# Reordering the projection steps and moving side work between scan groups on the tensor, scalar and vector engines

A Trainium2 kernel in raw Bass, reviewed for correctness before it was run.

## The reference

~~~python
import numpy as np
import jax
import jax.numpy as jnp
def _softmax(x, axis=-1):
    return jax.nn.softmax(x, axis=axis)
def _gelu(x):
    return jax.nn.gelu(x, approximate=True)
def _silu(x):
    return jax.nn.silu(x)
def _sigmoid(x):
    return jax.nn.sigmoid(x)
def _layernorm(x, axis=-1, eps=1e-05):
    m = jnp.mean(x, axis=axis, keepdims=True)
    v = jnp.var(x, axis=axis, keepdims=True)
    return (x - m) / jnp.sqrt(v + eps)
def _scatter_add(tgt, idx, src, axis=0):
    return tgt.at[idx].add(src)
def _segment_sum(src, seg, n):
    return jax.ops.segment_sum(src, seg, n)
kernel_name = 'mk_seq_postln_d1_jaxref_r8_6f9bcb'
def setup_inputs(seed: int=0):
    np.random.seed(seed)
    _w = jnp.asarray
    def _L0_attn_setup():
        import jax, jax.numpy as jnp
        import numpy as np
        from jax import lax
        B_SZ, L, D_INNER, D_STATE, DT_RANK = (2, 256, 256, 16, 64)
        key = jax.random.key(seed)
        k = jax.random.split(key, 6)
        x = jax.random.normal(k[0], (B_SZ, L, D_INNER), dtype=jnp.float32)
        A = jnp.tile(jnp.arange(1, D_STATE + 1, dtype=jnp.float32)[None, :], (D_INNER, 1))
        A_log = jnp.log(A)
        D = jnp.ones((D_INNER,), dtype=jnp.float32)
        dt_init_std = DT_RANK ** (-0.5)
        W_x = jax.random.normal(k[1], (DT_RANK + 2 * D_STATE, D_INNER), dtype=jnp.float32) * D_INNER ** (-0.5)
        W_dt = jax.random.uniform(k[2], (D_INNER, DT_RANK), dtype=jnp.float32, minval=-dt_init_std, maxval=dt_init_std)
        dt = jnp.exp(jax.random.uniform(k[3], (D_INNER,), dtype=jnp.float32) * (np.log(0.1) - np.log(0.001)) + np.log(0.001))
        dt = jnp.clip(dt, 0.001, None)
        b_dt = dt + jnp.log(-jnp.expm1(-dt))
        return {'x': x, 'A_log': A_log, 'D': D, 'W_x': W_x, 'W_dt': W_dt, 'b_dt': b_dt}
    _L0_attn_in = _L0_attn_setup()
    def _L0_ffn_setup():
        import jax, jax.numpy as jnp
        import numpy as np
        B, S, H = (4, 256, 256)
        INTER = 512
        E = 8
        TOPK = 2
        SHARED_I = INTER * 2
        def moe_forward(hidden_states, router_w, w1, w2, w_gate, w_up, w_down):
            b, s, h = hidden_states.shape
            x = hidden_states.reshape(-1, h)
            T = x.shape[0]
            logits = x @ router_w
            top_logits, top_indices = jax.lax.top_k(logits, TOPK)
            scores = jax.nn.softmax(top_logits, axis=-1)
            flat_idx = top_indices.reshape(-1)
            sorted_pos = jnp.argsort(flat_idx, stable=True)
            permuted = x[sorted_pos // TOPK]
            expert_ids = flat_idx[sorted_pos]
            out = jnp.zeros((T * TOPK, h), x.dtype)
            for e in range(E):
                mask = (expert_ids == e)[:, None]
                f1 = permuted * mask @ w1[e]
                g, u = jnp.split(f1, 2, axis=-1)
                act = jax.nn.silu(g) * u
                out = out + jnp.where(mask, act @ w2[e], 0.0)
            unperm = jnp.zeros_like(out).at[sorted_pos].set(out)
            combined = (unperm.reshape(T, TOPK, h) * scores[..., None]).sum(axis=1)
            shared = jax.nn.silu(x @ w_gate) * (x @ w_up) @ w_down
            return (combined + shared).reshape(b, s, h)
        key = jax.random.key(seed)
        ks = jax.random.split(key, 7)
        s = 0.02
        return {'hidden_states': jax.random.normal(ks[0], (B, S, H), jnp.float32), 'router_w': jax.random.normal(ks[1], (H, E), jnp.float32) * s, 'w1': jax.random.normal(ks[2], (E, H, 2 * INTER), jnp.float32) * s, 'w2': jax.random.normal(ks[3], (E, INTER, H), jnp.float32) * s, 'w_gate': jax.random.normal(ks[4], (H, SHARED_I), jnp.float32) * s, 'w_up': jax.random.normal(ks[5], (H, SHARED_I), jnp.float32) * s, 'w_down': jax.random.normal(ks[6], (SHARED_I, H), jnp.float32) * s}
    _L0_ffn_in = _L0_ffn_setup()
    _d = {'L0_attn_x': _L0_attn_in['x'], 'L0_attn_A_log': _L0_attn_in['A_log'], 'L0_attn_D': _L0_attn_in['D'], 'L0_attn_W_x': _L0_attn_in['W_x'], 'L0_attn_W_dt': _L0_attn_in['W_dt'], 'L0_attn_b_dt': _L0_attn_in['b_dt'], 'L0_ffn_router_w': _L0_ffn_in['router_w'], 'L0_ffn_w1': _L0_ffn_in['w1'], 'L0_ffn_w2': _L0_ffn_in['w2'], 'L0_ffn_w_gate': _L0_ffn_in['w_gate'], 'L0_ffn_w_up': _L0_ffn_in['w_up'], 'L0_ffn_w_down': _L0_ffn_in['w_down']}
    _x0 = _d['L0_attn_x']
    _d['L0_attn_x'] = jax.random.normal(jax.random.fold_in(jax.random.key(seed), 1), (4, 512, 256), dtype=_x0.dtype)
    del _x0
    return _d
def reference(L0_attn_x, L0_attn_A_log, L0_attn_D, L0_attn_W_x, L0_attn_W_dt, L0_attn_b_dt, L0_ffn_router_w, L0_ffn_w1, L0_ffn_w2, L0_ffn_w_gate, L0_ffn_w_up, L0_ffn_w_down):
    def _L0_attn_ref(x, A_log, D, W_x, W_dt, b_dt):
        import jax, jax.numpy as jnp
        import numpy as np
        from jax import lax
        B_SZ, L, D_INNER, D_STATE, DT_RANK = (2, 256, 256, 16, 64)
        A = -jnp.exp(A_log)
        xp = jnp.einsum('bld,pd->blp', x, W_x)
        delta_p = xp[..., :DT_RANK]
        B_proj = xp[..., DT_RANK:DT_RANK + D_STATE]
        C_proj = xp[..., DT_RANK + D_STATE:]
        delta = jax.nn.softplus(jnp.einsum('blr,dr->bld', delta_p, W_dt) + b_dt)
        A_bar = jnp.exp(jnp.einsum('bld,dn->bldn', delta, A))
        Bx = jnp.einsum('bld,bln->bldn', delta, B_proj) * x[..., None]
        def step(h, inp):
            Ab_t, bx_t, c_t = inp
            h = Ab_t * h + bx_t
            y_t = jnp.einsum('bdn,bn->bd', h, c_t)
            return (h, y_t)
        h0 = jnp.zeros((x.shape[0], D_INNER, D_STATE), dtype=x.dtype)
        _, ys = lax.scan(step, h0, (A_bar.transpose(1, 0, 2, 3), Bx.transpose(1, 0, 2, 3), C_proj.transpose(1, 0, 2)))
        y = ys.transpose(1, 0, 2)
        return y + x * D
    def _L0_ffn_ref(hidden_states, router_w, w1, w2, w_gate, w_up, w_down):
        import jax, jax.numpy as jnp
        import numpy as np
        B, S, H = (4, 256, 256)
        INTER = 512
        E = 8
        TOPK = 2
        SHARED_I = INTER * 2
        def moe_forward(hidden_states, router_w, w1, w2, w_gate, w_up, w_down):
            b, s, h = hidden_states.shape
            x = hidden_states.reshape(-1, h)
            T = x.shape[0]
            logits = x @ router_w
            top_logits, top_indices = jax.lax.top_k(logits, TOPK)
            scores = jax.nn.softmax(top_logits, axis=-1)
            flat_idx = top_indices.reshape(-1)
            sorted_pos = jnp.argsort(flat_idx, stable=True)
            permuted = x[sorted_pos // TOPK]
            expert_ids = flat_idx[sorted_pos]
            out = jnp.zeros((T * TOPK, h), x.dtype)
            for e in range(E):
                mask = (expert_ids == e)[:, None]
                f1 = permuted * mask @ w1[e]
                g, u = jnp.split(f1, 2, axis=-1)
                act = jax.nn.silu(g) * u
                out = out + jnp.where(mask, act @ w2[e], 0.0)
            unperm = jnp.zeros_like(out).at[sorted_pos].set(out)
            combined = (unperm.reshape(T, TOPK, h) * scores[..., None]).sum(axis=1)
            shared = jax.nn.silu(x @ w_gate) * (x @ w_up) @ w_down
            return (combined + shared).reshape(b, s, h)
        return moe_forward(hidden_states, router_w, w1, w2, w_gate, w_up, w_down)
    x = L0_attn_x
    x = _layernorm(x + _L0_attn_ref(x, L0_attn_A_log, L0_attn_D, L0_attn_W_x, L0_attn_W_dt, L0_attn_b_dt), axis=-1)
    x = _layernorm(x + _L0_ffn_ref(x, L0_ffn_router_w, L0_ffn_w1, L0_ffn_w2, L0_ffn_w_gate, L0_ffn_w_up, L0_ffn_w_down), axis=-1)
    return x
_drawn_inputs = setup_inputs
def setup_inputs(seed=0):
    import zlib
    import numpy as np
    out = dict(_drawn_inputs(seed))
    spreads = {'L0_attn_D': (1.0, 0.2)}
    factors = {'L0_ffn_router_w': 3.848, 'L0_ffn_w1': 3.322, 'L0_ffn_w2': 3.325}
    for name, (base, spread) in spreads.items():
        noise = np.random.default_rng([zlib.crc32(name.encode()), seed]).standard_normal(out[name].shape)
        drawn = base * np.exp(spread * noise) if base else spread * noise
        out[name] = jnp.asarray(drawn.astype(out[name].dtype))
    for name, factor in factors.items():
        out[name] = (out[name] * factor).astype(out[name].dtype)
    return out
~~~

## The kernel before

This version passed the check below.

Parts that the change does not touch are left out, as marked.

~~~python
from contextlib import ExitStack
import numpy as np
import concourse.bass as bass
from concourse import mybir
P = 128
NB = 4
L = 512
T = NB * L
D = 256
DT = D // P
NS = 16
GC = P // NS
NG = D // GC
NQ = NG // 4
R = 64
TT = L // P
E = 8
INTER = 512
SI = 1024
NI = SI // P
NBLK = (2 * T) // P + E - 1
REGION = T
NLIST = E * REGION + P
TRASH = T
EPS = 1e-5
F32 = mybir.dt.float32
F32R = mybir.dt.float32r
BF16 = mybir.dt.bfloat16
I32 = mybir.dt.int32
ACT = mybir.ActivationFunctionType
ALU = mybir.AluOpType
AX = mybir.AxisListType.X
ds = bass.ds
PREP = ["dp", "B", "z0", "z1", "C"]
MIDDLE = (["back0", "back1", "logits", "g0", "u0", "g1", "u1", "g2", "u2", "ranks"]
          + [f"{w}{i}" for i in range(3, NI) for w in "gu"])
DOWN = ["down0", "down1"]
TURN = ["turn0", "turn1"]
ORDER = PREP + MIDDLE + DOWN + TURN
BANK = {n: k % 3 for k, n in enumerate(ORDER)}
FIRST, SECOND = range(0, 9), range(9, NG)
TENSOR_AT = {0: ["down0.0"], 2: ["down0.1"], 3: ["down0.2"], 4: ["down0.3"], 5: ["down1.0"],
             6: ["down1.1", "turn0", "turn1"], 7: ["down1.2"], 8: ["down1.3"],
             9: ["dp"], 10: ["B"], 11: ["z0", "z1"], 12: ["C"], 13: ["back0", "back1"], 15: ["logits", "g0"],
             16: ["u0"], 17: ["g1"], 18: ["u1"], 19: ["g2"], 20: ["u2", "ranks"], 21: ["g3"], 22: ["u3"],
             23: ["g4"], 24: ["u4"], 25: ["g5"], 26: ["u5"], 27: ["g6"], 28: ["u6"], 29: ["g7"], 30: ["u7"]}
SCALAR_AT = {9: ["turn0", "turn1"], 10: ["dp"], 11: ["B"], 12: ["z0", "z1"], 13: ["C", "log"],
             14: ["back0", "back1"], 16: ["g0"], 17: ["hi0"], 18: ["g1"], 19: ["hi1", "ex"], 20: ["g2"],
             22: ["g3"], 24: ["g4"], 26: ["g5"], 28: ["g6"], 30: ["g7"]}
VECTOR_AT = {4: ["down0"], 6: ["turn0", "turn1"], 8: ["down1"], 14: ["back0", "back1"], 15: ["logits", "delta"],
             16: ["first", "dx"], 17: ["u0"], 18: ["second", "lo0"], 19: ["u1"], 20: ["ex", "lo1"],
             21: ["u2", "ranks"], 23: ["u3"], 24: ["rows0"], 25: ["u4"], 26: ["rows1"], 27: ["u5"], 29: ["u6"],
             31: ["u7"]}
POOL_AT = {0: ["scatter4", "scatter5"], 1: ["scatter6", "scatter7"], 4: ["landed"], 7: ["turn0", "turn1"],
           18: ["g0"], 20: ["g1"], 22: ["g2"], 24: ["g3"], 26: ["g4"], 27: ["scatter0", "scatter1"],
           28: ["g5"], 29: ["scatter2", "scatter3"], 30: ["g6"], 31: ["g7"]}
SHARED_ACT = {22: 0, 24: 1, 26: 2, 28: 3}
SHARED_DVE = {23: 0, 25: 1, 27: 2, 29: 3}
LAST_QUAD_AT = 2
Y1_AT, Y0_AT = 2, 22
RT_STEPS = 30
PREP_STEPS = PREP + ["log", "delta", "dx", "hi0", "hi1", "lo0", "lo1"]
def side_steps(table, b, n):
    for name in table.get(n, ()):
        late = name.startswith("down") or name == "landed" or (name.startswith("scatter") and n in FIRST)
        m = b + (1 if name in PREP_STEPS else -2 if late else -1)
        if not isinstance(b, int) or 0 <= m < NB:
            yield m, name
def last_post(table):
    return [(n, name) for n in SECOND for name in table.get(n, ())
            if name not in PREP_STEPS and name not in TURN]
W1_EARLY = 8
SPLIT_AT = {"back1": [0], "ex": [1], **{f"g{i}": [i] for i in range(2, NI)}}
SPLIT_AFTER = {"back1": [0], "ex": [1], **{f"u{i}": [i] for i in range(2, NI)}}
W1_FREE = {8: "u7", 12: "down1"}
SCAN_ACT, SETUP_ACT, SCAN_DVE, SETUP_DVE = 4, 8, 6, 10
def in_bank(k, names):
    return sum(BANK[n] == k for n in names)
def uses(m, name):
    k = BANK[name]
    u = m + (-1 if name in PREP else 0 if name in TURN else 1)
    inside = not isinstance(u, int)
    prep, middle, turn = in_bank(k, PREP), in_bank(k, MIDDLE + DOWN), in_bank(k, TURN)
    if inside:
        before, there = (u + 1) * prep + (u - 1) * middle + u * turn, ORDER
    else:
        before = min(u + 1, NB) * prep + max(u - 1, 0) * middle + min(max(u, 0), NB) * turn
        there = ((PREP if u < NB - 1 else []) + (MIDDLE + DOWN if u > 0 else []) + (TURN if 0 <= u < NB else []))
    return before + in_bank(k, [n for n in ORDER[:ORDER.index(name)] if n in there]) + 1
PACK = [("wp", DT * R), ("wbc", 2 * DT * P), ("bdt", DT), ("dpar", DT), ("alog", NG), ("ysel", 4 * 32),
        ("ident", P), ("lower", 2 * P), ("rw", DT * E), ("rev", E), ("region", E), ("expert", E), ("block", NBLK)]
COL = {}
for _name, _n in PACK:
    COL[_name] = (sum(n for _, n in COL.values()) if COL else 0, _n)
NPACK = sum(n for _, n in PACK)
def program(nc, A, out):
    xn_d = nc.dram_tensor("xn_rows", [T + P, D], F32).ap()
    acc_d = nc.dram_tensor("acc_rows", [T + P, D], F32).ap()
    list_d = nc.dram_tensor("slot_list", [NLIST, 2], I32).ap()
    with ExitStack() as ctx:
        top = [(nc.sbuf_base + 63) // 64 * 64]
        def at(name, shape, dt=F32, offset=None):
            size = int(np.prod(shape[1:])) * (2 if dt == BF16 else 4)
            if offset is None:
                offset = top[0]
                top[0] += (size + 31) // 32 * 32
            return nc.alloc_sbuf_tensor_at(name, shape, dt, offset=offset)
        def sem(name):
            return ctx.enter_context(nc.semaphore(name))
        pk = at("pack", [P, NPACK])
        def col(name, rows=P):
            o, n = COL[name]
            return pk[0:rows, o:o + n]
        ident = col("ident")
        rev, region = col("rev"), col("region")
        lower = at("lower", [P, 2, P], BF16)
        tok = at("tok", [P, T // P], I32)
        bn = at("bn", [P, TT, 6])
        mv = at("mv", [P, TT, 2])
        ve = at("ve", [P, TT])
        mhalf = at("mhalf", [P, TT])
        rstd = at("rstd", [P, TT])
        nbias = at("nbias", [P, TT])
        offs = at("offs", [P, TT + 1, E])
        lst_rows = at("lst_rows", [P, 4, 2], I32)
        lst = at("lst", [P, 4, 2], I32)
        lg = at("lg", [P, TT, E])
        lg2 = at("lg2", [P, TT, E])
        eq = at("eq", [P, 2, TT, E])
        key = at("key", [P, 2, TT, E])
        oh = at("oh", [P, 2, TT, E])
        oh_b = at("oh_b", [P, TT, E], BF16)
        rk = at("rk", [P, TT, E])
        rk2 = at("rk2", [P, TT, E])
        pr = at("pr", [P, 2, TT, E])
        mx = at("mx", [P, 2, TT])
        kk = at("kk", [P, 2, TT])
        gap = at("gap", [P, TT])
        ex = at("ex", [P, TT])
        den = at("den", [P, TT])
        sc = at("sc", [P, 2, TT])
        posf = at("posf", [P, 2, TT])
        pos = at("pos", [P, 2, TT], I32)
        ent = at("ent", [P, 2, TT, 2], I32)
        rw = at("rw", [P, DT, 2, E], F32R)
        cnt = at("cnt", [1, 5, E])
        cnti = at("cnti", [1, 2, E], I32)
        btw = at("btw", [1, NBLK, E])
        btc = at("btc", [1, 8, NBLK])
        info = at("info", [1, 2, NBLK], I32)
        rT_offset = top[0]
        rT = at("rT", [P, DT, L])
        xn4 = at("xn4", [P, TT, D])
        xhi = at("xhi", [P, DT, L], F32R)
        xlo = at("xlo", [P, DT, L], F32R)
        wd = at("wd", [P, NI, D])
        th_offset = top[0]
        th = at("th", [P, 2, L])
        gh = at("gh", [P, 2, L])
        act_offset = top[0]
        act = at("act", [P, NI, L])
        wg_hi = at("wg_hi", [P, 2, DT, SI], F32R)
        wg_lo = at("wg_lo", [P, 2, DT, SI], F32R)
        sel_raw = at("sel_raw", [P, 8, P], F32, th_offset)
        wg_raw = at("wg_raw", [P, 2, DT, SI], F32, act_offset)
        epoch = top[0]
        xT = at("xT", [P, DT, T])
        hl = [at("hl_delta", [P, 2, 4, L], F32R), at("hl_dx", [P, 2, 4, L], F32R)]
        bc = at("bc", [P, 2, 2, L])
        rel = at("rel", [P, DT, L])
        lnt = at("lnt", [P, DT, L])
        hi = [at("hi_delta", [P, DT, L], F32R), at("hi_dx", [P, DT, L], F32R)]
        lo = [at("lo_delta", [P, DT, L], F32R), at("lo_dx", [P, DT, L], F32R)]
        dps = at("dps", [R, L])
        bx = at("bx", [P, 2, L])
        h = at("h", [P, 4, L])
        hc = at("hc", [P, 8, L])
        sel = at("sel", [P, 8, P], F32R)
        wdt = at("wdt", [R, D])
        aneg = at("aneg", [P, NG])
        dp1 = at("dp1", [P, DT])
        end_scan = top[0]
        assert end_scan <= nc.sbuf_usable_end, (end_scan, nc.sbuf_usable_end)
        w1_bytes = 2 * DT * 2 * INTER * 4
        w1_offset = epoch - E // 2 * w1_bytes
        assert w1_offset == th_offset - NI * D * 4
        w1 = at("w1", [P, E, 2, DT, 2 * INTER], F32R, w1_offset)
        top[0] = epoch + E // 2 * w1_bytes
        w2 = at("w2", [P, E, INTER // P, D])
        w1_raw = at("w1_raw", [P, 3, 2 * INTER])
        ab = at("ab", [P, 2, INTER])
        ob = at("ob", [P, 2, D])
        assert top[0] <= nc.sbuf_usable_end
        xb = at("xb", [P, 4, D], F32, rT_offset)
        sg = at("sg", [P, 2, INTER], F32, rT_offset + 4 * D * 4)
        xbT = at("xbT", [P, 2, 2, DT, P], F32R, rT_offset + 8 * D * 4)
        aT = at("aT", [P, 2, INTER], F32, rT_offset + 12 * D * 4)
        top[0] = w1_offset
        fin = at("fin", [P, NB, TT, D])
        fin_o = at("fin_o", [P, NB, TT, D])
        fin_bn = at("fin_bn", [P, NB * TT, 6])
        fin_mv = at("fin_mv", [P, NB * TT, 2])
        fin_ve = at("fin_ve", [P, NB * TT])
        fin_rs = at("fin_rs", [P, NB * TT])
        fin_nb = at("fin_nb", [P, NB * TT])
        fin_half = at("fin_half", [P, NB * TT])
        assert top[0] <= w1_offset + E * w1_bytes
        bank = [ctx.enter_context(nc.psum_tensor(f"bank{k}", [P, L], F32)) for k in range(8)]
        da, dxp, yp, work = bank[0:2], bank[2:4], bank[4], bank[5:8]
        gate_p, up_p = [bank[0], bank[2]], [bank[1], bank[3]]
        xt_p, at_p, out_p = bank[4], bank[5], bank[6:8]
        packed = sem("packed")
        x_in = sem("x_in")
        sel_in = sem("sel_in")
        wdt_in = sem("wdt_in")
        shared_in = sem("shared_in")
        down_in = sem("down_in")
        tok_in = sem("tok_in")
        const_ready = sem("const_ready")
        dconst = sem("dconst")
        full = [sem(f"work_full{k}") for k in range(3)]
        drained = [sem(f"work_drained{k}") for k in range(3)]
        z_exp = sem("z_exp")
        z_log = sem("z_log")
        delta_ready = sem("delta_ready")
        dx_ready = sem("dx_ready")
        hi_ready = sem("hi_ready")
        lo_ready = sem("lo_ready")
        moved = sem("moved")
        decay_in = sem("decay_in")
        drive_in = sem("drive_in")
        decay_ready = sem("decay_ready")
        bx_ready = sem("bx_ready")
        scanned = sem("scanned")
        hc_ready = sem("hc_ready")
        y_quads = sem("y_quads")
        y_taken = sem("y_taken")
        stats = sem("stats")
        bn_step = sem("bn_step")
        rs_step = sem("rs_step")
        rstd_ready = sem("rstd_ready")
        xn_out = sem("xn_out")
        xhi_ready = sem("xhi_ready")
        picked = sem("picked")
        ex_ready = sem("ex_ready")
        rt_step = sem("rt_step")
        ent_ready = sem("ent_ready")
        scattered = sem("scattered")
        gated_ready = sem("gated_ready")
        sums_out = sem("sums_out")
        info_ready = sem("info_ready")
        raw_in = [sem(f"raw_in{k}") for k in range(3)]
        hi_split = sem("hi_split")
# ... lines 254 to 305 left out
        def _(pe):
# ... lines 307 to 311 left out
            def prep(m, name):
                w = None
                tok0 = start(pe, m)
                if name == "dp":
                    if isinstance(m, int):
                        pe.wait_ge(x_in, 16 * (m + 1))
                    w = fill(m, name)
                    for k in range(DT):
                        mm = nc.tensor.matmul(w[0:R, :], col("wp")[:, k * R:(k + 1) * R], xT[:, k, ds(tok0, L)],
                                              start=(k == 0), stop=(k == DT - 1))
                elif name in ("z0", "z1"):
                    w = fill(m, name)
                    dt = int(name[1])
                    if dt == 0:
                        drain_of(pe, m, "dp")
                    mm = nc.tensor.matmul(w[:, :], wdt[:, dt * P:(dt + 1) * P], dps[:, :], start=True, stop=True)
                else:
# ... lines 329 to 349 left out
            def post(m, name):
                if name in ("turn0", "turn1"):
                    i = int(name[4])
                    if i == 0:
# ... lines 354 to 359 left out
                    mm.then_inc(full[BANK[name]], 1)
                elif name in ("back0", "back1"):
                    dt = int(name[4])
                    if dt == 0:
                        drain_of(pe, m, "turn1")
                    w = fill(m, name)
                    for t in range(TT):
                        mm = nc.tensor.transpose(w[:, t * P:(t + 1) * P], xn4[:, t, dt * P:(dt + 1) * P], ident)
                    mm.then_inc(full[BANK[name]], 1)
                elif name == "logits":
                    drain_of(pe, m, "back1")
                    w = fill(m, name)
                    for t in range(TT):
# ... lines 373 to 377 left out
                    mm.then_inc(full[BANK[name]], 1)
                elif name == "ranks":
                    pe.wait_ge(picked, m + 1)
                    w = fill(m, name)
# ... lines 382 to 406 left out
            def batch(b, groups):
                par = parity(pe, b)
                for n in groups:
# ... lines 410 to 419 left out
                    for m, name in side_steps(TENSOR_AT, b, n):
                        (prep if name in PREP else post)(m, name)
            pe.wait_ge(packed, 16)
            pe.wait_ge(wdt_in, 16)
            for name in ("dp", "z0", "z1", "B", "C"):
                prep(0, name)
            pe.wait_ge(const_ready, SCAN_ACT)
# ... lines 427 to 436 left out
            for piece in range(4):
                post(NB - 2, f"down0.{piece}")
            sum_quad(NB - 1, NQ - 1)
            for name in TURN:
                post(NB - 1, name)
            for piece in range(4):
                post(NB - 2, f"down1.{piece}")
            for n, name in last_post(TENSOR_AT):
                post(NB - 1, name)
# ... lines 446 to 505 left out
        def _(se):
            act_ = nc.scalar.activation
            def prep(m, name):
                if name == "dp":
                    w = filled(se, m, name)
                    act_(dps[:, :], w[0:R, :], ACT.Copy).then_inc(drained[BANK[name]], 1)
                elif name in ("z0", "z1"):
                    dt = int(name[1])
                    if not (isinstance(m, int) and m == 0):
# ... lines 515 to 518 left out
                    act_(rel[:, dt, :], w[:, :], ACT.Relu, bias=bias).then_inc(drained[BANK[name]], 1)
                elif name == "log":
                    drain_of(se, m, "z1")
                    act_(lnt[:, :, :], lnt[:, :, :], ACT.Exp, scale=-1.0).then_inc(z_exp, 1)
                    se.wait_ge(z_exp, m + 1)
# ... lines 524 to 536 left out
            def post(m, name):
                if name in ("turn0", "turn1"):
                    i = int(name[4])
                    se.wait_ge(rstd_ready, 2 * m + i + 1)
                    if i == 0:
                        se.wait_ge(xn_out, 16 * (m + 1))
                        if not (isinstance(m, int) and m == 0):
                            drain_of(se, m - 1, "down1")
                    w = filled(se, m, name)
                    for t in range(2):
                        a = act_(xn4[:, 2 * i + t, :], w[:, t * D:(t + 1) * D], ACT.Identity,
                                 bias=nbias[:, 2 * i + t:2 * i + t + 1], scale=rstd[:, 2 * i + t:2 * i + t + 1])
                    a.then_inc(drained[BANK[name]], 1)
                elif name in ("back0", "back1"):
                    dt = int(name[4])
                    w = filled(se, m, name)
                    act_(xhi[:, dt, :], w[:, :], ACT.Copy).then_inc(xhi_ready, 1)
                elif name == "ex":
                    se.wait_ge(picked, m + 1)
                    act_(ex[:, :], gap[:, :], ACT.Exp).then_inc(ex_ready, 1)
                else:
                    i = int(name[1:])
# ... lines 559 to 565 left out
            def batch(b, groups):
                for n in groups:
                    se.wait_ge(decay_in, NG * b + n + 1)
                    act_(da[n % 2][:, :], da[n % 2][:, :], ACT.Exp,
                         scale=aneg[:, n:n + 1]).then_inc(decay_ready, 1)
                    for m, name in side_steps(SCALAR_AT, b, n):
                        (prep if name in PREP_STEPS else post)(m, name)
                    if isinstance(b, int) and b == 0 and n in SHARED_ACT:
# ... lines 574 to 579 left out
            act_(lower[:, :, :].rearrange("p k e -> p (k e)"), col("lower"), ACT.Copy).then_inc(const_ready, 1)
            for name in ("dp", "z0", "z1", "log", "B", "C"):
                prep(0, name)
            se.wait_ge(sel_in, 16)
            act_(sel[:, :, :], sel_raw[:, :, :], ACT.Copy).then_inc(const_ready, 1)
            for name in ("hi0", "hi1"):
                prep(0, name)
            se.wait_ge(dconst, SCAN_DVE)
# ... lines 588 to 599 left out
            for name in TURN:
                post(NB - 1, name)
            for n, name in last_post(SCALAR_AT):
                post(NB - 1, name)
                for j in SPLIT_AT.get(name, ()):
# ... lines 605 to 648 left out
        def _(ve_):
            tt = nc.vector.tensor_tensor
            chain = {"k": 0}
            def prep(m, name):
                if name == "delta":
                    ve_.wait_ge(z_log, m + 1)
                    tt(out=rel[:, :, :], in0=rel[:, :, :], in1=lnt[:, :, :], op=ALU.add).then_inc(delta_ready, 1)
                elif name == "dx":
                    t0 = start(ve_, m)
                    ve_.wait_ge(delta_ready, m + 1)
# ... lines 659 to 690 left out
            def post(m, name):
# ... lines 692 to 697 left out
                def per_expert(ap):
                    return ap.unsqueeze(1).to_broadcast([P, TT, E])
                if name in ("turn0", "turn1"):
                    i = int(name[4])
                    w = filled(ve_, m, name)
# ... lines 703 to 709 left out
                    s.then_inc(stats, 1)
                elif name in ("back0", "back1"):
                    dt = int(name[4])
                    ve_.wait_ge(xhi_ready, DT * m + dt + 1)
                    w = filled(ve_, m, name)
                    tt(out=xlo[:, dt, :], in0=w[:, :], in1=xhi[:, dt, :].bitcast(F32),
                       op=ALU.subtract).then_inc(drained[BANK[name]], 1)
                elif name == "logits":
                    chain["k"] = 0
                    w = filled(ve_, m, name)
                    parts = w[:, 0:2 * TT * E].rearrange("p (t s e) -> p t s e", s=2, e=E)
                    link(nc.vector.tensor_copy(lg[:, :, :], parts[:, :, 0, :]))
                    tt(out=lg[:, :, :], in0=lg[:, :, :], in1=parts[:, :, 1, :],
                       op=ALU.add).then_inc(drained[BANK[name]], 1)
                elif name in ("first", "second"):
                    k = 1 if name == "second" else 0
                    src = (lg, lg2)[k]
                    if k == 0:
                        drain_of(ve_, m, "logits")
                    link(nc.vector.tensor_reduce(out=mx[:, k, :], in_=src[:, :, :], axis=AX, op=ALU.max))
                    link(tt(out=eq[:, k], in0=src[:, :, :], in1=per_token(mx[:, k, :]), op=ALU.is_equal))
# ... lines 731 to 737 left out
                    else:
                        link(tt(out=gap[:, :], in0=mx[:, 1, :], in1=mx[:, 0, :], op=ALU.subtract))
                        tt(out=oh_b[:, :, :], in0=oh[:, 0], in1=oh[:, 1], op=ALU.add).then_inc(picked, 1)
                elif name == "ex":
                    ve_.wait_ge(ex_ready, m + 1)
                    link(nc.vector.tensor_scalar_add(den[:, :], ex[:, :], 1.0))
                    link(nc.vector.reciprocal(sc[:, 0, :], den[:, :]))
                    link(tt(out=sc[:, 1, :], in0=ex[:, :], in1=sc[:, 0, :], op=ALU.mult))
                elif name == "ranks":
                    w = filled(ve_, m, name)
                    tot = w[:, TT * E:2 * TT * E].rearrange("p (t e) -> p t e", e=E)
# ... lines 749 to 754 left out
                    link(tt(out=rk2[:, :, :], in0=rk[:, :, :], in1=per_expert(region), op=ALU.add))
                elif name in ("rows0", "rows1"):
                    k = int(name[4])
                    t0 = m * TT if isinstance(m, int) else ve_.snap(m * TT)
# ... lines 759 to 780 left out
            def batch(b, groups):
# ... lines 782 to 784 left out
                for n in groups:
# ... lines 786 to 792 left out
                    if n == Y0_AT:
                        take_y(b, 0)
                    for m, name in side_steps(VECTOR_AT, b, n):
                        (prep if name in PREP_STEPS else post)(m, name)
                    if isinstance(b, int) and b == 0 and n in SHARED_DVE:
# ... lines 798 to 808 left out
            tt(out=rw[:, :, 1, :], in0=col("rw").rearrange("p (k e) -> p k e", e=E),
               in1=rw[:, :, 0, :].bitcast(F32), op=ALU.subtract).then_inc(dconst, 1)
            for name in ("delta", "dx", "lo0", "lo1"):
                prep(0, name)
            ve_.wait_ge(dconst, SCAN_DVE)
# ... lines 814 to 820 left out
            batch(NB - 1, SECOND)
            post(NB - 2, "down0")
            take_y(NB - 1, 1)
            for name in TURN:
                post(NB - 1, name)
            post(NB - 2, "down1")
            def split(j):
                ve_.wait_ge(hi_split, j + 1)
                at_ = w1[:, E - 1 - j // DT, :, j % DT, :]
                tt(out=at_[:, 1, :], in0=w1_raw[:, j % 3, :], in1=at_[:, 0, :].bitcast(F32),
                   op=ALU.subtract).then_inc(lo_split, 1)
            for n, name in last_post(VECTOR_AT):
                post(NB - 1, name)
                for j in SPLIT_AFTER.get(name, ()):
# ... lines 835 to 869 left out
            for j in (8, 9):
                split(j)
            post(NB - 1, "down0")
            for j in (10, 11):
                split(j)
            post(NB - 1, "down1")
            def rows_lo(i, c):
                ve_.wait_ge(xb_hi_ready, 4 * i + c + 1)
# ... lines 878 to 913 left out
        def _(po):
# ... lines 915 to 927 left out
            def post(m, name):
                if name in ("turn0", "turn1"):
                    i = int(name[4])
                    po.wait_ge(stats, 2 * m + i + 1)
# ... lines 932 to 1011 left out
        def _(sp):
# ... lines 1013 to 1033 left out
            def store(m, name):
                dst = rows_of((xn_d, acc_d)[name == "down1"], m)
                src = xn4[:, :, :]
                if name == "down1" and not (isinstance(m, int) and m == NB - 1):
                    src = gh[:, :, :].rearrange("p i (t d) -> p (i t) d", d=D)
                drain_of(sp, m, name)
                alone(sp)
                sp.dma_start(dst, src).then_inc((xn_out, sums_out)[name == "down1"], 16)
            moves(0)
            for b in range(1, NB):
# ... lines 1044 to 1052 left out
            with sp.Fori(1, NB - 1) as b:
                store(b - 1, "turn1")
                moves(b + 1)
                store(b - 1, "down1")
            store(NB - 2, "turn1")
            def load_piece(j):
                if j >= 3:
# ... lines 1060 to 1076 left out
            for j in range(3):
                load_piece(j)
            store(NB - 2, "down1")
            store(NB - 1, "turn1")
            sp.dma_start(w2[:, :, :, :], A["w2"]).then_inc(w2_in, 16)
            for j in range(3, 12):
# ... lines 1083 to 1087 left out
            for j in range(12, 15):
                load_piece(j)
            store(NB - 1, "down1")
            load_piece(15)
            for c in range(4):
# ... lines 1093 to 1109 left out
def kernel(**inputs):
# ... lines 1111 to 1138 left out
    for name, v in (("rev", E - np.arange(E)), ("region", REGION * np.arange(E)), ("expert", np.arange(E)),
                    ("block", np.arange(NBLK))):
        parts[name] = np.tile(v.astype(np.float32), (P, 1))
# ... lines 1142 to 1157 left out
    args = {n: nc.dram_tensor(f"in_{n}", a.shape, mybir.dt.from_np(a.dtype), kind="ExternalInput").ap()
            for n, a in arrays.items()}
    out = nc.dram_tensor("out", (T, D), F32, kind="ExternalOutput").ap()
# ... lines 1161 to 1164 left out
~~~

## The change

The per-batch preparation of the next scan is reordered so that the delta path starts earlier. `z0`/`z1` now follow `dp` directly, ahead of `B` and `C`, and the softplus log, `delta`, `dx` and `hi` move to earlier scan groups. The Vector work this displaces (`lo0`, `lo1`, `ex`, `ranks`, `rows0`, `rows1`) is spread over later groups, so that no single group carries too much side work. Bank assignment and semaphore counts follow from `ORDER`, and the loop now uses the same order as the prologue.

~~~diff
--- before.py
+++ after.py
@@ -30,9 +30,9 @@
 ACT = mybir.ActivationFunctionType
 ALU = mybir.AluOpType
 AX = mybir.AxisListType.X
 ds = bass.ds
-PREP = ["dp", "B", "z0", "z1", "C"]
+PREP = ["dp", "z0", "z1", "B", "C"]
 MIDDLE = (["back0", "back1", "logits", "g0", "u0", "g1", "u1", "g2", "u2", "ranks"]
           + [f"{w}{i}" for i in range(3, NI) for w in "gu"])
 DOWN = ["down0", "down1"]
 TURN = ["turn0", "turn1"]
@@ -40,18 +40,18 @@
 BANK = {n: k % 3 for k, n in enumerate(ORDER)}
 FIRST, SECOND = range(0, 9), range(9, NG)
 TENSOR_AT = {0: ["down0.0"], 2: ["down0.1"], 3: ["down0.2"], 4: ["down0.3"], 5: ["down1.0"],
              6: ["down1.1", "turn0", "turn1"], 7: ["down1.2"], 8: ["down1.3"],
-             9: ["dp"], 10: ["B"], 11: ["z0", "z1"], 12: ["C"], 13: ["back0", "back1"], 15: ["logits", "g0"],
+             9: ["dp"], 10: ["z0", "z1"], 11: ["B"], 12: ["C"], 13: ["back0", "back1"], 15: ["logits", "g0"],
              16: ["u0"], 17: ["g1"], 18: ["u1"], 19: ["g2"], 20: ["u2", "ranks"], 21: ["g3"], 22: ["u3"],
              23: ["g4"], 24: ["u4"], 25: ["g5"], 26: ["u5"], 27: ["g6"], 28: ["u6"], 29: ["g7"], 30: ["u7"]}
-SCALAR_AT = {9: ["turn0", "turn1"], 10: ["dp"], 11: ["B"], 12: ["z0", "z1"], 13: ["C", "log"],
-             14: ["back0", "back1"], 16: ["g0"], 17: ["hi0"], 18: ["g1"], 19: ["hi1", "ex"], 20: ["g2"],
+SCALAR_AT = {9: ["turn0", "turn1"], 10: ["dp"], 11: ["z0", "z1", "log"], 12: ["B"], 13: ["C"],
+             14: ["back0", "back1"], 15: ["hi0"], 16: ["g0"], 17: ["hi1"], 18: ["g1"], 19: ["ex"], 20: ["g2"],
              22: ["g3"], 24: ["g4"], 26: ["g5"], 28: ["g6"], 30: ["g7"]}
-VECTOR_AT = {4: ["down0"], 6: ["turn0", "turn1"], 8: ["down1"], 14: ["back0", "back1"], 15: ["logits", "delta"],
-             16: ["first", "dx"], 17: ["u0"], 18: ["second", "lo0"], 19: ["u1"], 20: ["ex", "lo1"],
-             21: ["u2", "ranks"], 23: ["u3"], 24: ["rows0"], 25: ["u4"], 26: ["rows1"], 27: ["u5"], 29: ["u6"],
-             31: ["u7"]}
+VECTOR_AT = {4: ["down0"], 6: ["turn0", "turn1"], 8: ["down1"], 12: ["delta"], 13: ["dx"], 14: ["back0", "back1"],
+             15: ["logits"], 16: ["first"], 17: ["u0"], 18: ["second"], 19: ["u1"], 20: ["lo0"],
+             21: ["u2", "ex"], 22: ["ranks"], 23: ["u3"], 24: ["lo1"], 25: ["u4"], 26: ["rows0"], 27: ["u5"],
+             28: ["rows1"], 29: ["u6"], 31: ["u7"]}
 POOL_AT = {0: ["scatter4", "scatter5"], 1: ["scatter6", "scatter7"], 4: ["landed"], 7: ["turn0", "turn1"],
            18: ["g0"], 20: ["g1"], 22: ["g2"], 24: ["g3"], 26: ["g4"], 27: ["scatter0", "scatter1"],
            28: ["g5"], 29: ["scatter2", "scatter3"], 30: ["g6"], 31: ["g7"]}
 SHARED_ACT = {22: 0, 24: 1, 26: 2, 28: 3}
~~~

## The check

The check is the build for the chip, then a run in the instruction-level simulator with its race detector on. The run must end, and the outputs must be finite and agree with the reference within bounds. The ways it can end:

A. it passes
B. a data race: two accesses to the same memory (SBUF, PSUM or DRAM) that nothing orders, a PSUM bank conflict among them
C. a semaphore race: a wait that different increments can meet, or an increment or clear that is not ordered with a wait and can change what the wait sees
D. deadlock or hang: instructions wait on each other for ever, whether the build finds the cycle, the simulator stops, or the run times out
E. NaN or inf turns up in an output or on the way
F. wrong values: finite, but they differ from the reference by more than the check allows
G. a read of memory that was never written or still holds another tile's data, or an access out of bounds
H. the build refuses the kernel: no space, an operand or instruction that the hardware rules do not allow, or a check of the builder such as low-precision accumulation
I. the chip stops the program with an error

## The review, before the run

**Work banks.** `BANK` changes inside PREP only. It was dp 0, B 1, z0 2, z1 0, C 1; it is now dp 0, z0 1, z1 2, B 0, C 1. Bank totals stay 2/2/1, so the `before` term of `uses` is unchanged, and `back0` still starts on bank 2. The Tensor order (9 dp, 10 z0 z1, 11 B, 12 C, 13 back0 back1) matches `ORDER` in every bank. The prologue already ran dp, z0, z1, B, C. Safe.

**Bank waits in a loop trip.**
- z0 needs turn1 drained (Scalar 9), and z1 needs down1 drained (Vector 8).
- B needs dp (Scalar 10), and C needs z0 (Scalar 11).
- back0 needs z1 (Scalar 11), back1 needs B (Scalar 12), and logits needs C (Scalar 13).
- g4 at Tensor 23 needs ranks, now drained at Vector 22.

Each wait listed points to an earlier group, so these waits form no cycle.

**Softplus chain.** Log at Scalar 11 precedes delta at Vector 12, then dx at 13, hi0/hi1 at Scalar 15/17, lo0/lo1 at Vector 20/24. B and C (Scalar 12, 13) still precede hi0, so anything ordered through `hi_ready` still covers `bc`. z0 overwrites `rel` one group earlier, at 11. The last reader, lo0 of the previous batch, ran at group 20 of the trip before. The guarding wait is in left-out lines but is counted by batch.

**Routing chain.** `link` counts from logits to rows1. The order logits, first, second, ex, ranks, rows0, rows1 is kept, so the step counts hold. rows0 at 26 still precedes scatter0 at Pool 27. If that scatter needs rows1 (Vector 28), Pool only waits; Vector 28 needs nothing that late from Pool.

**The tail deserves the least trust.** After the last batch, `last_post(VECTOR_AT)` replays the same table for m = NB-1 and hangs the w1 splits on step names:
`SPLIT_AFTER = {"back1": [0], "ex": [1], **{f"u{i}": [i] for i in range(2, NI)}}`.

The old Vector order was u1 (19), ex (20), u2 (21), which gives splits 0, 1, 2, 3. The new table has `21: ["u2", "ex"]`, so u2 comes before ex and the splits run 0, 2, 1, 3. `SPLIT_AFTER` was not changed. The Scalar table keeps ex (19) before g2 (20), so the hi splits still run 0, 1, 2.

`split(j)` reads `w1_raw[:, j % 3, :]` and ends in `.then_inc(lo_split, 1)`. `lo_split` is one counter with no index, so its value stands for "pieces 0..j done" only when the pieces are split in order. `load_piece(j)` has an `if j >= 3:` guard whose body is left out. With three slots and one counter, its natural wait is `lo_split` >= j-2.

With numbers:
- split(0) brings `lo_split` to 1, and load 3 goes into slot 0. Correct.
- split(2) waits `hi_split` >= 3. Scalar reaches that after g2 without needing Vector's ex, so nothing hangs. `lo_split` is now 2.
- load 4 waits for 2, passes, and starts its DMA into slot 4 % 3 = 1.
- Vector still has ex to run (a wait on `ex_ready`, three linked operations) and then split(1), which reads slot 1. Its only wait is `hi_split` >= 2, met long before.

Nothing orders the DMA write of `w1_raw[:, 1, :]` against that Vector read. As the Trainium skill's "Trainium Architecture — The Big Picture" says, engines run in parallel and only semaphores order them. Scalar's own read of slot 1 is covered, because split(2) waited for three hi splits. After split(1) the count is 3 and the sequence is in step again.

If the DMA landed first, the low part for piece 1 would be piece 4's raw weights minus piece 1's high part, hence wrong values. The race detector should report the unordered pair first.

What could rescue it is a stronger wait in the left-out lines of `load_piece` or of the `range(3, 12)` loop. No visible line suggests one.

**Numerics, shapes and space** are untouched.

Chances: A 9%, B 80%, C 3%, D 4%, E 0.5%, F 2%, G 0.5%, H 0.5%, I 0.5%.

Forecast: B

## The result

The version failed with a data race.

~~~text
RaceCondition: Single-core race (core 0)
READ(w1_raw_117) without proper synchronization with prior op WRITE(w1_raw_117) that updates raw_in1 to 32, but this READ only waited on raw_in1 >= 16. The prior op is SDMA packets on HWDGE queue of SP (qSPDynamicHW) engines 0,1,2,3,4,5,6,7,8,9,10,11,12,13,14,15 (#57 on engine 0).
Prior Instruction I-7182 :  SP DMACopy wait:S[lo_split]>=2 out=[dt.float32@w1_raw_117_set+1024:[[3072, 128], [1, 1024]]] in=[dt.float32@in_w1_set+4096:[[16384, 128], [1, 1024]]] queue=qSPDynamicHW mode=Copy oob_is_err=True cce_op=AluOpType.bypass single_packet=False ant_dge_precooked=True  update:S[raw_in1]+=16
Current Instruction I-5665 : DVE TensorTensor wait:S[hi_split]>=2 out=[dt.float32r@w1_115_set+31744:[[32768, 128], [1, 1024]]] in=[dt.float32@w1_raw_117_set+1024:[[3072, 128], [1, 1024]], dt.float32@w1_115_set+29696:[[32768, 128], [1, 1024]]] op=AluOpType.subtract  update:S[lo_split]++1
~~~

## The repair

A later version passed the same check. Against the failing version:

~~~diff
--- before.py
+++ after.py
@@ -64,20 +64,20 @@
     for name in table.get(n, ()):
         late = name.startswith("down") or name == "landed" or (name.startswith("scatter") and n in FIRST)
         m = b + (1 if name in PREP_STEPS else -2 if late else -1)
         if not isinstance(b, int) or 0 <= m < NB:
             yield m, name
 def last_post(table):
     return [(n, name) for n in SECOND for name in table.get(n, ())
             if name not in PREP_STEPS and name not in TURN]
 W1_EARLY = 8
-SPLIT_AT = {"back1": [0], "ex": [1], **{f"g{i}": [i] for i in range(2, NI)}}
-SPLIT_AFTER = {"back1": [0], "ex": [1], **{f"u{i}": [i] for i in range(2, NI)}}
+SPLIT_AT = {"back1": [0], **{f"g{i}": [i] for i in range(1, NI)}}
+SPLIT_AFTER = {"back1": [0], **{f"u{i}": [i] for i in range(1, NI)}}
 W1_FREE = {8: "u7", 12: "down1"}
 SCAN_ACT, SETUP_ACT, SCAN_DVE, SETUP_DVE = 4, 8, 6, 10
 def in_bank(k, names):
     return sum(BANK[n] == k for n in names)
 def uses(m, name):
     k = BANK[name]
     u = m + (-1 if name in PREP else 0 if name in TURN else 1)
     inside = not isinstance(u, int)
     prep, middle, turn = in_bank(k, PREP), in_bank(k, MIDDLE + DOWN), in_bank(k, TURN)
~~~

## Why

**The fault.** Two tables that no longer agree cause it. The change put `ex` behind `u2` in `VECTOR_AT`: `21: ["u2", "ex"], 22: ["ranks"]`. It left `SPLIT_AFTER = {"back1": [0], "ex": [1], **{f"u{i}": [i] for i in range(2, NI)}}` as it was. After the last batch, Vector replays its table through `last_post(VECTOR_AT)` and runs `for j in SPLIT_AFTER.get(name, ()):`, so the table's order decides the order of the splits. Before the change it was u1, ex, u2 and the splits ran 0, 1, 2. After it, it is u1, u2, ex and they run 0, 2, 1.

Every split ends in `.then_inc(lo_split, 1)`, which counts splits and does not say which. With three raw slots (`j % 3`), a load has to know that the piece three earlier has been split. A wait for a count of j - 2 shows that when the splits run in order, and does not when a later split can be counted in place of an earlier one.

**How the message comes about.**
- The DMA reads `in_w1_set+4096`. Pieces are 1024 elements, so this is piece 4. It writes `w1_raw_117_set+1024`, which is slot 4 % 3 = 1. It waits `S[lo_split]>=2`.
- The Vector instruction writes `w1_115_set+31744` and reads 29696. For j = 1, `w1[:, E - 1 - j // DT, :, j % DT, :]` gives 7·4096 + 1024 = 29696 for the high half and 31744 for the low half. So this is `split(1)`, waiting `S[hi_split]>=2`.
- Split 0 and split 2 bring `lo_split` to 2. The wait passes and piece 4 starts into slot 1 while Vector has still to run `ex` and `split(1)`.
- Piece 1 was the slot's first load (`raw_in1` 16) and piece 4 is the second (32). The read is ordered only after 16, presumably through Scalar's high split, whose wait is in left-out lines.

**The repair.** The `SPLIT_AFTER` line removes the fault: `{"back1": [0], **{f"u{i}": [i] for i in range(1, NI)}}`. Split 1 now follows `u1` at group 19, ahead of `u2` at 21, so the order is 0, 1, 2 again. `lo_split` reaches 2 only after `split(1)` has read slot 1. This is a cure, because the count is true again; nothing was loosened to quiet the detector. It also ties splits 1 to 7 to steps of the same number, so moving `ex` can no longer reorder them.

The `SPLIT_AT` line does the same on Scalar. There the order was already right: `ex` at 19 came before `g2` at 20, so the high splits ran 0, 1, 2. By the visible code that edit is for symmetry and is not needed against this race. The `SPLIT_AFTER` line alone, or `["ex", "u2"]` in group 21, should also do (both not run).

The PREP reorder, the `BANK` values and the earlier softplus steps stay in the passing version, so they are not at fault.

**Not settled.** The message does not show how much of piece 4 had landed when the read ran.

## On a chip

It can do harm: piece 4's transfer and Vector's read of slot 1 are ordered by nothing, so the low part of piece 1 could become some of piece 4's raw weights minus piece 1's high part, which is wrong. This rests on the code and on the Trainium skill's "DMA: Bandwidth & Descriptors", which says that a DMA's semaphore wait happens on the issuing sequencer before dispatch, so once `lo_split` reads 2 nothing tied to `split(1)` holds the transfer back. Whether the data would land in time was not run on a chip.

## The review in hindsight

The review forecast B and named the pair that the tool reported: piece 4's load into slot 1 against `split(1)` on Vector.

The deciding step was to leave the loop, where bank and semaphore counts all balance, and replay the edited table through its second user, `last_post(VECTOR_AT)`. Listing the old order u1, ex, u2 beside the new order u1, u2, ex gave "the splits run 0, 2, 1, 3", and the unindexed `.then_inc(lo_split, 1)` turned that into a load released too early.

The wait inside `load_piece` was left out, so "`lo_split` >= j-2" was an inference, stated as such. The tool's `wait:S[lo_split]>=2` on piece 4 confirms it for that piece. The review also checked that Scalar's order was intact and that no wait formed a cycle, which kept it from D. No real flaw stands out.

## What to carry to other kernels

When a schedule table is reordered, find every reader of the table, including the prologue and the tail that replay it with other work hung on the step names, and write out the resulting order for each engine. A semaphore that counts completions stands for "items 0..j are done" if the producer finishes them in index order, and a count of j + 1 does not if a later item can be counted first, so any reorder of the producer must be checked against each wait on that count. In a ring of slots, one swapped pair can be enough to release a slot whose reader has not run yet. Hang numbered work on steps that carry the same number, so that moving an unrelated step cannot reorder it.
